# A change to a kernel

A Trainium2 kernel in raw Bass for eight cores. Each change is traced through the code before it is run; then its result is given, and at the end why.

## The inputs

The reference program's inputs, by name, type and shape, before any split over the cores:

~~~text
dense_ctx: float32 [1024, 16]
ids: int32 [1024, 39]
tbl_0: float32 [12500, 16]
tbl_1: float32 [125000, 16]
tbl_2: float32 [1250, 16]
tbl_3: float32 [1250, 16]
tbl_4: float32 [12500, 16]
tbl_5: float32 [1000, 16]
tbl_6: float32 [1250, 16]
tbl_7: float32 [12500, 16]
tbl_8: float32 [12500, 16]
tbl_9: float32 [125000, 16]
tbl_10: float32 [1250, 16]
tbl_11: float32 [12500, 16]
tbl_12: float32 [12500, 16]
tbl_13: float32 [125000, 16]
tbl_14: float32 [12500, 16]
tbl_15: float32 [1250, 16]
tbl_16: float32 [1250, 16]
tbl_17: float32 [1250, 16]
tbl_18: float32 [1000, 16]
tbl_19: float32 [1250, 16]
tbl_20: float32 [12500, 16]
tbl_21: float32 [12500, 16]
tbl_22: float32 [125000, 16]
tbl_23: float32 [125000, 16]
tbl_24: float32 [125000, 16]
tbl_25: float32 [1250, 16]
tbl_26: float32 [125000, 16]
tbl_27: float32 [125000, 16]
tbl_28: float32 [125000, 16]
tbl_29: float32 [1250, 16]
tbl_30: float32 [1250, 16]
tbl_31: float32 [1000, 16]
tbl_32: float32 [1250, 16]
tbl_33: float32 [125000, 16]
tbl_34: float32 [12500, 16]
tbl_35: float32 [1000, 16]
tbl_36: float32 [1250, 16]
tbl_37: float32 [12500, 16]
tbl_38: float32 [125000, 16]
W_top1: float32 [272, 512]
b_top1: float32 [512]
W_top2: float32 [512, 256]
b_top2: float32 [256]
W_top3: float32 [256, 1]
L0_rec_W0: float32 [1521, 128]
L0_rec_W1: float32 [4992, 128]
~~~

## The kernel

This version passes the check below. Parts that the changes do not touch are left out, as marked.

~~~python
import concourse.bass as bass
from concourse import mybir
from contextlib import ExitStack
import itertools
CORES = 8
BATCH, FIELDS, DIM, CIN = 1024 // CORES, 39, 16, 128
DENSE, HID1, HID2 = 16, 512, 256
P = 128
COLS = 512
CHUNK_B = COLS // DIM
CHUNKS = BATCH // CHUNK_B
BLOCKS = COLS // P
BLOCK_B = P // DIM
QUARTERS = 4
QROWS = P // QUARTERS
QB = QROWS // DIM
GW = FIELDS + 1
SPLIT = 3
ROWS = SPLIT * FIELDS
NEAR_J = 10
NEAR_P = 125
NEAR_W = NEAR_J * DIM + 1
NEAR = 17
NEAR_PER_BANK = COLS // NEAR_W
NEAR_BANKS = -(-NEAR // NEAR_PER_BANK)
NEAR_PIECES = [(0, 3), (3, 9), (9, 17)]
NEAR_RUNS = [(0, 1, 3), (1, 2, 3), (3, 2, 3), (5, 1, 2)]
FAR_GROUPS = [(17, 27), (27, 35), (35, 39)]
GROUPS = [(0, 9), (9, 17)] + FAR_GROUPS
SPLIT_STEPS = [(g, step) for g in range(len(GROUPS)) for step in range(2)]
REPS = 4
PRODUCTS = [(0, 1), (0, 2), (1, 2), (0, 3), (1, 3), (2, 3)]
FULL = len(PRODUCTS)
TILES = FULL + 1
HALF = P // 2
SEL_W = REPS * P + 2 * HALF + FIELDS
EMB_COL = REPS * P + 2 * HALF
TILE_ORDER = [(0, t) for t in range(FULL)] + [("pair", 0)] + [(1, t) for t in range(FULL)] + \
    [(2, t) for t in range(FULL)] + [("pair", 2)] + [(3, t) for t in range(FULL)]
REP_ORDER = [(0, r) for r in range(REPS)] + [("pair", 0, 0), ("pair", 0, 1)] + [(1, r) for r in range(REPS)] + \
    [(2, r) for r in range(REPS)] + [("pair", 2, 0), ("pair", 2, 1)] + [(3, r) for r in range(REPS)]
REP_BANKS = (4, 5)
DVE_KEPT = (0, 1)
PROD_SLOTS = 14
GRAM_BANKS = (2, 3, 6, 7)
WARM_SPLIT = 8
def field_rows():
    points = list(itertools.product(range(3), repeat=3))
    at = {x: i for i, x in enumerate(points)}
    directions = [v for v in points if any(v) and next(c for c in v if c) == 1]
    def direction(v):
        v = tuple(c % 3 for c in v)
        lead = next(c for c in v if c)
        return directions.index(tuple(c * lead % 3 for c in v))
    lines = set()
    for k, v in enumerate(directions):
        for x in points:
            on = [at[tuple((a + t * b) % 3 for a, b in zip(x, v))] for t in range(3)]
            lines.add(tuple(sorted(on)) + (len(points) + k,))
    for u, v in itertools.combinations(directions, 2):
        on = {direction(u), direction(v), direction([a + b for a, b in zip(u, v)]),
              direction([a + 2 * b for a, b in zip(u, v)])}
        lines.add(tuple(sorted(len(points) + k for k in on)))
    quads, triples = [], []
    for line in sorted(lines):
        on = [f for f in line if f < FIELDS]
        (quads if len(on) == 4 else triples).append(on)
    used = P - len(quads)
    quads += [on + on[0:1] for on in triples[:used]]
    squared = {on[0] for on in triples[:used]}
    left = [(f, f) for f in range(FIELDS) if f not in squared]
    left += [pair for on in triples[used:] for pair in itertools.combinations(on, 2)]
    assert len(quads) == P and len(left) <= HALF
    return quads, left
def tile_done(c, t):
    return TILE_ORDER.index((c, t)) + 1
def rep_done(*rep):
    return REP_ORDER.index(rep) + 1
def act_kept(*rep):
    return [x for x in REP_ORDER if x != DVE_KEPT].index(rep) + 1
def chunk_done(c):
    return max(tile_done(c, FULL - 1), tile_done("pair", c - c % 2))
def build(nc, a, tables, out):
    fp32, bf16, i32, i16 = mybir.dt.float32, mybir.dt.bfloat16, mybir.dt.int32, mybir.dt.int16
    ALU, ACT, AXIS = mybir.AluOpType, mybir.ActivationFunctionType, mybir.AxisListType
    M1, M2 = HID1 // P, HID2 // P
    ctx = ExitStack()
    with ctx:
        def sb(name, shape, dt=fp32):
            return ctx.enter_context(nc.sbuf_tensor(name, shape, dt))
        def sem(name):
            return ctx.enter_context(nc.semaphore(name))
# ... lines 93 to 96 left out
        wide_ids = sb("wide_ids_sb", [P, NEAR, BATCH], i16)
# ... lines 98 to 100 left out
        emb = sb("emb", [P, FIELDS, DIM])
        parts = sb("parts", [P, DIM, ROWS], bf16)
# ... lines 103 to 110 left out
        x1_t = sb("x1_t", [P, CHUNKS, BLOCKS, CIN])
        emb_t = sb("emb_t", [P, CHUNKS, BLOCKS, FIELDS])
        emb_diag = sb("emb_diag", [P, CHUNKS, BLOCKS, QB, GW])
        warm = sb("warm", [P, COLS], bf16)
        gram = sb("gram", [P, GW, BATCH])
        room = gram[:, :, :].rearrange("p m b -> p (m b)")
        near_sb = room[:, 0:NEAR * NEAR_W].rearrange("p (t w) -> p t w", w=NEAR_W)
# ... lines 118 to 122 left out
        sel_f = sb("sel_f", [ROWS, SEL_W])
        sel = sb("sel_b", [ROWS, SEL_W], bf16)
        id_f = sb("id_f", [P, P])
        id_b = sb("id_b", [P, P], bf16)
        mask = sb("mask", [P, QB])
        w0a = sb("w0a_sb", [P, TILES, CIN])
        w0b = sb("w0b_sb", [P, TILES, CIN])
        w0 = sb("w0", [P, TILES, CIN])
        w1_sb = sb("w1_sb", [P, FIELDS, CIN])
        wt1_z = sb("wt1_z", [P, 2, HID1])
        wt1_d = sb("wt1_d", [DENSE, HID1])
        dense_sb = sb("dense_sb", [DENSE, BATCH])
# ... lines 135 to 138 left out
        banks = ctx.enter_context(nc.psum_tensor("banks", [P, 8, COLS], fp32))
        def x1_t_ps(c, q):
            return banks[:, c % 2, q * CIN:(q + 1) * CIN]
        def rep_ps(*rep):
            return banks[:, REP_BANKS[REP_ORDER.index(rep) % 2], :]
        EMB_T_CHUNKS = [(0, 3), (3, 4)]
        def emb_t_ps(i):
            c0, c1 = EMB_T_CHUNKS[i]
            return banks[:, 2 + i, 0:(c1 - c0) * BLOCKS * FIELDS].rearrange("p (c q m) -> p c q m", q=BLOCKS, m=FIELDS)
        def gram_ps(g):
            return banks[:, GRAM_BANKS[g], 0:BLOCKS * QB * GW]
        HALF_D = DIM // 2
        COPIED = [slice(0, CHUNK_B), slice(CHUNK_B, 2 * CHUNK_B), slice(2 * CHUNK_B, BATCH)]
        def parts_ps(g):
            return banks[:, 2 + g, :].bitcast(bf16).rearrange("p (d b) -> p d b", b=P)
        def near_ps(bank, k):
            return banks[:, bank, 0:k * NEAR_W].rearrange("p (t w) -> p t w", w=NEAR_W)
        w0b_ps = [banks[:, 6, 0:COLS], banks[:, 7, 0:TILES * CIN - COLS]]
        w0_flat, w0a_flat, w0b_flat = (x[:, :, :].rearrange("p t o -> p (t o)") for x in (w0, w0a, w0b))
        W0_PIECES = [(0, COLS), (COLS, TILES * CIN)]
        z2_ps = banks[:, 2, 0:BATCH]
        def h1_ps(m):
            return banks[:, (0, 1, 4, 5)[m], 0:BATCH]
        def h2_ps(m):
            return banks[:, (3, 6)[m], 0:BATCH]
        y_ps = banks[0:1, 7, 0:BATCH]
        ids_loaded, wide_ids_loaded = sem("ids_loaded"), sem("wide_ids_loaded")
        near_loaded = [sem(f"near_loaded{i}") for i in range(len(NEAR_PIECES))]
        numbers_loaded, table_loaded = sem("numbers_loaded"), sem("table_loaded")
        sel_loaded, id_loaded, mask_loaded = sem("sel_loaded"), sem("id_loaded"), sem("mask_loaded")
        w0_loaded, w1_loaded, top_loaded = sem("w0_loaded"), sem("w1_loaded"), sem("top_loaded")
        y_stored = sem("y_stored")
        far_gathered = [sem(f"far_gathered{i}") for i in range(len(FAR_GROUPS))]
        ids_near_ready, warm_ready = sem("ids_near_ready"), sem("warm_ready")
        distance_ready, one_hot_ready = sem("distance_ready"), sem("one_hot_ready")
        near_picked = sem("near_picked")
        item_ready, item_mask_ready = sem("item_ready"), sem("item_mask_ready")
        masked_ready, near_done = sem("masked_ready"), sem("near_done")
        rounded, rest_split = sem("rounded"), sem("rest_split")
        sel_ready, id_ready, diag_ones = sem("sel_ready"), sem("id_ready"), sem("diag_ones")
        w0b_passed, w0_summed = sem("w0b_passed"), sem("w0_summed")
        parts_turned = sem("parts_turned")
        parts_t_act_ready, parts_t_dve_ready = sem("parts_t_act_ready"), sem("parts_t_dve_ready")
        rep_ready, kept_ready, kept_dve_ready = sem("rep_ready"), sem("kept_ready"), sem("kept_dve_ready")
        prod_ready, tile_added, x1_t_copied = sem("prod_ready"), sem("tile_added"), sem("x1_t_copied")
        emb_turned, emb_t_copied, diag_ready = sem("emb_turned"), sem("emb_t_copied"), sem("diag_ready")
        gram_ready, gram_copied, gram_dve_copied = sem("gram_ready"), sem("gram_copied"), sem("gram_dve_copied")
        z2_ready, z2_copied = sem("z2_ready"), sem("z2_copied")
# ... lines 187 to 189 left out
        def chunk_cols(c):
            return all_t[:, c * CHUNK_B:(c + 1) * CHUNK_B, :].rearrange("p b d -> p (b d)")
        def split_view(g):
            f0, f1 = GROUPS[g]
            part = [parts[:, :, s * FIELDS + f0:s * FIELDS + f1] for s in range(SPLIT)]
            return emb[:, f0:f1, :].rearrange("p f d -> p d f"), part
        def kept_rep(*rep):
            return kept_pair[:, rep[2], :] if rep[0] == "pair" else kept[:, rep[0] % 2, rep[1], :]
        def prod_of(c, t):
            return prod[:, TILE_ORDER.index((c, t)) % PROD_SLOTS, :]
        def wait_kept(engine, *rep):
            if rep == DVE_KEPT:
                engine.wait_ge(kept_dve_ready, 1)
            else:
                engine.wait_ge(kept_ready, act_kept(*rep))
        def wait_product(engine, c, t):
            engine.wait_ge(prod_ready, tile_done(c, t))
        def wait_far(engine, i):
            engine.wait_ge(far_gathered[i], 16 * (FAR_GROUPS[i][1] - FAR_GROUPS[i][0]))
        block = ctx.enter_context(nc.Block())
        @block.sync
        def _(sp):
            sp.dma_start(ids_sb[:, :], a["ids"]).then_inc(ids_loaded, 16)
            sp.dma_start(wide_ids[:, :, :], a["wide_ids"]).then_inc(wide_ids_loaded, 16)
            sp.dma_start(numbers_sb[:, :], a["numbers"]).then_inc(numbers_loaded, 16)
            for i, (f0, f1) in enumerate(NEAR_PIECES):
                sp.dma_start(near_sb[:, f0:f1, :], a["near"][:, f0:f1, :]).then_inc(near_loaded[i], 16)
            sp.dma_start(id_f[:, :], a["ident"]).then_inc(id_loaded, 16)
            sp.dma_start(w0a[:, :, :], a["w0a"]).then_inc(w0_loaded, 16)
            sp.dma_start(w0b[:, :, :], a["w0b"]).then_inc(w0_loaded, 16)
            sp.dma_start(sel_f[:, :], a["sel"]).then_inc(sel_loaded, 16)
            sp.dma_start(mask[:, :], a["block_mask"]).then_inc(mask_loaded, 16)
            wait_far(sp, 0)
            wait_far(sp, 1)
            wait_far(sp, 2)
            sp.dma_start(w1_sb[:, :, :], a["w1"]).then_inc(w1_loaded, 16)
            sp.dma_start(wt1_z[:, :, :], a["wt1"][0:2 * P, :].rearrange("(k p) n -> p k n", p=P)).then_inc(top_loaded, 16)
            sp.dma_start(wt1_d[:, :], a["wt1"][2 * P:2 * P + DENSE, :]).then_inc(top_loaded, 16)
            sp.dma_start(dense_sb[:, :], a["dense_t"]).then_inc(top_loaded, 16)
            sp.dma_start(wt2_sb[:, :, :], a["wt2"].rearrange("(k p) n -> p k n", p=P)).then_inc(top_loaded, 16)
            sp.dma_start(b1_sb[:, :], a["b1"]).then_inc(top_loaded, 16)
            sp.dma_start(b2_sb[:, :], a["b2"]).then_inc(top_loaded, 16)
            sp.dma_start(wt3_sb[:, :], a["wt3"]).then_inc(top_loaded, 16)
            sp.wait_ge(y_ready, 1)
            sp.dma_start(out.rearrange("b a -> a b"), y_sb[:, :]).then_inc(y_stored, 16)
            sp.wait_ge(y_stored, 16)
        @block.gpsimd
        def _(pool):
            pool.wait_ge(ids_loaded, 16)
            for i, (f0, f1) in enumerate(FAR_GROUPS):
                for f in range(f0, f1):
                    pool.indirect_dma_start(emb[:, f, :], None, tables[f - NEAR],
                                            bass.IndirectOffsetOnAxis(ap=ids_sb[:, f:f + 1], axis=0)
                                            ).then_inc(far_gathered[i], 16)
            pool.wait_ge(mask_loaded, 16)
            for c in range(CHUNKS):
                nc.gpsimd.tensor_copy(emb_diag[:, c, :, :, FIELDS],
                                      mask[:, None, :].broadcast_to([P, BLOCKS, QB])).then_inc(diag_ones, 1)
            for c in range(CHUNKS):
                pool.wait_ge(emb_t_copied, 1 if c < EMB_T_CHUNKS[0][1] else 2)
                nc.gpsimd.tensor_tensor(emb_diag[:, c, :, :, 0:FIELDS],
                                        emb_t[:, c, :, None, :].broadcast_to([P, BLOCKS, QB, FIELDS]),
                                        mask[:, None, :, None].broadcast_to([P, BLOCKS, QB, FIELDS]),
                                        ALU.mult).then_inc(diag_ready, 1)
        @block.vector
        def _(dve):
            def multiply(c, t):
                n = TILE_ORDER.index((c, t))
                if c == "pair":
                    r, s = ("pair", t, 0), ("pair", t, 1)
                else:
                    r, s = ((c, x) for x in PRODUCTS[t])
                wait_kept(dve, *r)
                wait_kept(dve, *s)
                if n >= PROD_SLOTS:
                    dve.wait_ge(tile_added, n - PROD_SLOTS + 1)
                nc.vector.tensor_tensor(prod_of(c, t), kept_rep(*r), kept_rep(*s), ALU.mult).then_inc(prod_ready, 1)
            def rest(g, step):
                e, part = split_view(g)
                dve.wait_ge(rounded, SPLIT_STEPS.index((g, step)) + 1)
                dst = e if step == 0 else part[2]
                nc.vector.tensor_tensor(dst, e, part[step], ALU.subtract).then_inc(rest_split, 1)
            def parts_copy(piece):
                dve.wait_ge(parts_turned, 2)
                b = COPIED[piece]
                nc.vector.tensor_copy(all_t[:, b, HALF_D:DIM],
                                      parts_ps(1)[0:ROWS, :, b].rearrange("p d b -> p b d")).then_inc(parts_t_dve_ready, 1)
            def add_w0(i):
                k0, k1 = W0_PIECES[i]
                dve.wait_ge(w0_loaded, 32)
                dve.wait_ge(w0b_passed, i + 1)
                nc.vector.tensor_tensor(w0_flat[:, k0:k1], w0a_flat[:, k0:k1], w0b_ps[i], ALU.add).then_inc(w0_summed, 1)
            def gram_copy(c, g):
                dve.wait_ge(gram_ready, c * QUARTERS + g + 1)
                b0 = c * CHUNK_B + g * BLOCK_B
                nc.vector.tensor_copy(gram[:, :, b0:b0 + BLOCK_B],
                                      gram_ps(g).rearrange("p (b m) -> p m b", m=GW)).then_inc(gram_dve_copied, 1)
            def near_hot(i):
                f0, f1 = NEAR_PIECES[i]
                dve.wait_ge(distance_ready, i + 1)
                nc.vector.tensor_scalar(one_hot[:, f0:f1, :], distance[:, f0:f1, :], NEAR_J / 2, None,
                                        ALU.is_lt).then_inc(one_hot_ready, 1)
            def near_item(n):
                bank0, count, k = NEAR_RUNS[n]
                f0, f1 = bank0 * NEAR_PER_BANK, bank0 * NEAR_PER_BANK + count * k
                first_rows = banks[:, bank0:bank0 + count, 0:k * NEAR_W].rearrange(
                    "p a (t w) -> p a t w", w=NEAR_W)[:, :, :, NEAR_W - 1]
                dve.wait_ge(near_picked, bank0 + count)
                nc.vector.tensor_tensor(item[:, f0:f1].rearrange("p (a t) -> p a t", t=k),
                                        ids_near[:, f0:f1].rearrange("p (a t) -> p a t", t=k), first_rows,
                                        ALU.subtract).then_inc(item_ready, 1)
            def near_item_mask(n):
                bank0, count, k = NEAR_RUNS[n]
                f0, f1 = bank0 * NEAR_PER_BANK, bank0 * NEAR_PER_BANK + count * k
                dve.wait_ge(item_ready, n + 1)
                nc.vector.tensor_tensor(item_mask[:, f0:f1, :],
                                        item[:, f0:f1, None].broadcast_to([P, f1 - f0, NEAR_J]),
                                        items_sb[:, None, :].broadcast_to([P, f1 - f0, NEAR_J]),
                                        ALU.is_equal).then_inc(item_mask_ready, 1)
            def near_mask(n, bank):
                k, b0 = NEAR_RUNS[n][2], bank * NEAR_PER_BANK
                rows = near_ps(bank, k)[:, :, 0:NEAR_J * DIM].rearrange("p t (j d) -> p t j d", d=DIM)
                dve.wait_ge(item_mask_ready, n + 1)
                nc.vector.tensor_tensor(masked[:, bank, 0:k, :, :], rows,
                                        item_mask[:, b0:b0 + k, :, None].broadcast_to([P, k, NEAR_J, DIM]),
                                        ALU.mult).then_inc(masked_ready, 1)
            def near_sum(n, bank):
                k, b0 = NEAR_RUNS[n][2], bank * NEAR_PER_BANK
                dve.wait_ge(masked_ready, bank + 1)
                nc.vector.tensor_reduce(emb[:, b0:b0 + k, :],
                                        masked[:, bank, 0:k, :, :].rearrange("p t j d -> p t d j"),
                                        AXIS.X, ALU.add).then_inc(near_done, 1)
# ... lines 322 to 329 left out
            near_item(0)
            near_item_mask(0)
            near_mask(0, 0)
            near_sum(0, 0)
            near_item(1)
            near_item_mask(1)
            near_mask(1, 1)
            near_mask(1, 2)
            near_sum(1, 1)
            near_sum(1, 2)
            near_item(2)
            near_item_mask(2)
            near_mask(2, 3)
            near_mask(2, 4)
            near_item(3)
            near_item_mask(3)
            near_mask(3, 5)
            rest(0, 0)
            near_sum(2, 3)
            near_sum(2, 4)
            near_sum(3, 5)
            rest(0, 1)
            for g in range(1, len(GROUPS)):
                rest(g, 0)
                rest(g, 1)
            parts_copy(0)
            add_w0(0)
            dve.wait_ge(rep_ready, rep_done(*DVE_KEPT))
            nc.vector.tensor_copy(kept_rep(*DVE_KEPT), rep_ps(*DVE_KEPT)).then_inc(kept_dve_ready, 1)
            multiply(0, 0)
            parts_copy(1)
            multiply(0, 1)
            multiply(0, 2)
            parts_copy(2)
            add_w0(1)
            for c, t in TILE_ORDER[3:]:
                multiply(c, t)
            gram_copy(CHUNKS - 1, 1)
            gram_copy(CHUNKS - 1, 3)
            for m in range(1, M1, 2):
                dve.wait_ge(h1_summed, m + 1)
                nc.vector.tensor_scalar(h1[:, m, :], h1_ps(m), b1_sb[:, m:m + 1], 0.0, ALU.add, ALU.max).then_inc(h1_dve, 1)
            dve.wait_ge(h2_summed, 2)
            nc.vector.tensor_scalar(h2[:, 1, :], h2_ps(1), b2_sb[:, 1:2], 0.0, ALU.add, ALU.max).then_inc(h2_dve, 1)
        @block.scalar
        def _(act):
            def keep(*rep):
                act.wait_ge(rep_ready, rep_done(*rep))
                if rep[0] in (2, 3):
                    wait_product(act, rep[0] - 2, FULL - 1)
                elif rep[0] == "pair" and rep[1]:
                    wait_product(act, "pair", 0)
                nc.scalar.copy(kept_rep(*rep), rep_ps(*rep)).then_inc(kept_ready, 1)
            def round_parts(g, step):
                e, part = split_view(g)
                if step:
                    act.wait_ge(rest_split, SPLIT_STEPS.index((g, 0)) + 1)
                nc.scalar.copy(part[step], e).then_inc(rounded, 1)
            def parts_copy(piece):
                act.wait_ge(parts_turned, 1)
                b = COPIED[piece]
                nc.scalar.copy(all_t[:, b, 0:HALF_D],
                               parts_ps(0)[0:ROWS, :, b].rearrange("p d b -> p b d")).then_inc(parts_t_act_ready, 1)
            def x1_t_copy(c):
                act.wait_ge(tile_added, chunk_done(c))
                nc.scalar.copy(x1_t[:, c, :, :].rearrange("p q o -> p (q o)"), banks[:, c % 2, :]).then_inc(x1_t_copied, 1)
            def emb_t_copy(i):
                c0, c1 = EMB_T_CHUNKS[i]
                act.wait_ge(emb_turned, i + 1)
                nc.scalar.copy(emb_t[:, c0:c1, :, :], emb_t_ps(i)).then_inc(emb_t_copied, 1)
            def gram_copy(c, g):
                act.wait_ge(gram_ready, c * QUARTERS + g + 1)
                b0 = c * CHUNK_B + g * BLOCK_B
                nc.scalar.copy(gram[:, :, b0:b0 + BLOCK_B],
                               gram_ps(g).rearrange("p (b m) -> p m b", m=GW)).then_inc(gram_copied, 1)
            act.wait_ge(warm_ready, 1)
            nc.scalar.activation(table_load[:, :], warm[0:1, 0:1], ACT.Abs).then_inc(table_loaded, 1)
            act.wait_ge(numbers_loaded, 16)
            act.wait_ge(wide_ids_loaded, 16)
            for f0, f1 in NEAR_PIECES:
                nc.scalar.activation(distance[:, f0:f1, :], wide_ids[:, f0:f1, :], ACT.Abs,
                                     bias=middle_sb).then_inc(distance_ready, 1)
            act.wait_ge(id_loaded, 16)
            nc.scalar.copy(id_b[:, :], id_f[:, :]).then_inc(id_ready, 1)
            act.wait_ge(near_done, 3)
            round_parts(0, 0)
            round_parts(0, 1)
            act.wait_ge(near_done, NEAR_BANKS)
            round_parts(1, 0)
            round_parts(1, 1)
            act.wait_ge(sel_loaded, 16)
            nc.scalar.copy(sel[:, :], sel_f[:, :]).then_inc(sel_ready, 1)
            for i in range(len(FAR_GROUPS)):
                wait_far(act, i)
                round_parts(2 + i, 0)
                round_parts(2 + i, 1)
            parts_copy(0)
            keep(0, 0)
            keep(0, 2)
            parts_copy(1)
            keep(0, 3)
            parts_copy(2)
            keep("pair", 0, 0)
# ... lines 433 to 454 left out
            for g in range(QUARTERS):
                gram_copy(2, g)
            x1_t_copy(3)
            gram_copy(3, 0)
            gram_copy(3, 2)
            act.wait_ge(z2_ready, 1)
            nc.scalar.copy(z2[:, :], z2_ps).then_inc(z2_copied, 1)
            for m in range(0, M1, 2):
                act.wait_ge(h1_summed, m + 1)
# ... lines 464 to 469 left out
        def _(pe):
            def turn_parts():
                for g in range(2):
                    for d in range(HALF_D):
                        mm = nc.tensor.transpose(parts_ps(g)[0:ROWS, d, :], parts[:, g * HALF_D + d, :], id_b[:, :])
                    mm.then_inc(parts_turned, 1)
            def bank_free(*rep):
                n = REP_ORDER.index(rep)
                if n >= 2:
                    wait_kept(pe, *REP_ORDER[n - 2])
            def replicate(c, r):
                bank_free(c, r)
                nc.tensor.matmul(rep_ps(c, r), sel[:, r * P:(r + 1) * P], chunk_cols(c),
                                 start=True, stop=True).then_inc(rep_ready, 1)
            def replicate_pair(c, r):
                bank_free("pair", c, r)
                col = REPS * P + r * HALF
                for i in range(2):
                    mm = nc.tensor.matmul(rep_ps("pair", c, r)[i * HALF:(i + 1) * HALF, :], sel[:, col:col + HALF],
                                          chunk_cols(c + i), start=True, stop=True)
                mm.then_inc(rep_ready, 1)
            def add_tile(c, t):
                pe.wait_ge(w0_summed, 1 if t * CIN < COLS else 2)
                wait_product(pe, c, t)
                if c == 2 and t == 0:
                    pe.wait_ge(x1_t_copied, 1)
                for q in range(BLOCKS):
                    mm = nc.tensor.matmul(x1_t_ps(c, q), prod_of(c, t)[:, q * P:(q + 1) * P], w0[:, t, :],
                                          start=(t == 0 and q == 0 and c % 2 == 0),
                                          stop=(t == FULL - 1 and q == BLOCKS - 1 and c % 2 == 1))
                mm.then_inc(tile_added, 1)
            def add_pair(c):
                pe.wait_ge(w0_summed, 2)
                wait_product(pe, "pair", c)
                if c:
                    pe.wait_ge(x1_t_copied, 2)
                for q in range(BLOCKS):
                    for i in range(2):
                        rows = slice(i * HALF, (i + 1) * HALF)
                        mm = nc.tensor.matmul(x1_t_ps(c + i, q), prod_of("pair", c)[rows, q * P:(q + 1) * P], w0[rows, FULL, :],
                                              start=(i == 1 and q == 0), stop=(i == 0 and q == BLOCKS - 1))
                mm.then_inc(tile_added, 1)
# ... lines 512 to 518 left out
            def gram_chunk(c):
                pe.wait_ge(x1_t_copied, c + 1)
                pe.wait_ge(diag_ready, c + 1)
                if c == 0:
                    pe.wait_ge(emb_t_copied, 2)
                    pe.wait_ge(w0_summed, 2)
                else:
                    pe.wait_ge(gram_copied, c * QUARTERS)
                for q in range(BLOCKS):
                    for g in range(QUARTERS):
                        rows = slice(g * QROWS, (g + 1) * QROWS)
                        mm = nc.tensor.matmul(gram_ps(g)[:, q * QB * GW:(q + 1) * QB * GW], x1_t[rows, c, q, :],
                                              emb_diag[rows, c, q, :, :].rearrange("p b m -> p (b m)"),
                                              start=True, stop=True)
                        if q == BLOCKS - 1:
                            mm.then_inc(gram_ready, 1)
            def dense_part(m):
                nc.tensor.matmul(h1_ps(m), wt1_d[:, m * P:(m + 1) * P], dense_sb[:, :], start=True, stop=False)
            def keep_warm(bank, count):
                for _ in range(count):
                    nc.tensor.matmul(banks[:, bank, :], warm[:, 0:P], warm[:, :], start=True, stop=True)
            for i, (f0, f1) in enumerate(NEAR_PIECES):
                pe.wait_ge(near_loaded[i], 16)
                pe.wait_ge(one_hot_ready, i + 1)
                for f in range(f0, f1):
                    bank, t = divmod(f, NEAR_PER_BANK)
                    mm = nc.tensor.matmul(banks[:, bank, t * NEAR_W:(t + 1) * NEAR_W], one_hot[:, f, :], near_sb[:, f, :],
                                          start=True, stop=True)
                    if f + 1 == NEAR or (f + 1) % NEAR_PER_BANK == 0:
                        mm.then_inc(near_picked, 1)
            pe.wait_ge(id_loaded, 16)
            pe.wait_ge(w0_loaded, 32)
            for i, (k0, k1) in enumerate(W0_PIECES):
                nc.tensor.matmul(w0b_ps[i], id_f[:, :], w0b_flat[:, k0:k1], start=True, stop=True).then_inc(w0b_passed, 1)
            wait_far(pe, 2)
            pe.wait_ge(warm_ready, 1)
            pe.wait_ge(near_done, NEAR_BANKS)
            keep_warm(4, WARM_SPLIT)
            pe.wait_ge(id_ready, 1)
            pe.wait_ge(rest_split, len(SPLIT_STEPS))
            turn_parts()
            pe.wait_ge(sel_ready, 1)
            pe.wait_ge(parts_t_act_ready, 1)
            pe.wait_ge(parts_t_dve_ready, 1)
# ... lines 563 to 612 left out
            add_tile(3, 4)
            add_tile(3, 5)
            pe.wait_ge(top_loaded, 7 * 16)
            for m in range(M1):
                if m == 1:
                    pe.wait_ge(x1_t_copied, CHUNKS)
                dense_part(m)
            gram_chunk(3)
            pe.wait_ge(gram_copied, CHUNKS * QUARTERS - 2)
            pe.wait_ge(gram_dve_copied, 2)
            pe.wait_ge(w1_loaded, 16)
            for m in range(FIELDS):
                mm = nc.tensor.matmul(z2_ps, w1_sb[:, m, :], gram[:, m, :], start=(m == 0), stop=(m == FIELDS - 1))
            mm.then_inc(z2_ready, 1)
            for m in range(M1):
                nc.tensor.matmul(h1_ps(m), wt1_z[:, 0, m * P:(m + 1) * P], gram[:, FIELDS, :], start=False, stop=False)
            pe.wait_ge(z2_copied, 1)
            for m in range(M1):
# ... lines 631 to 662 left out
def kernel(**inputs):
# ... lines 664 to 679 left out
    sel = np.zeros((ROWS, SEL_W), np.float32)
    for part in range(SPLIT):
# ... lines 682 to 693 left out
    w0 = inputs["L0_rec_W0"].reshape(FIELDS, FIELDS, CIN)[order][:, order].reshape(FIELDS * FIELDS, CIN)
    w0 = np.concatenate([w0, np.zeros((1, CIN), np.float32)])
    ab, ba = pair_rows(np, quads, left)
    w1 = inputs["L0_rec_W1"].reshape(FIELDS, CIN, CIN)[order]
    shared = {
        "near": near,
        "numbers": np.concatenate([middle, np.tile(np.arange(NEAR_J, dtype=np.float32), (P, 1))], axis=1),
# ... lines 701 to 711 left out
    for core in range(CORES):
# ... lines 713 to 718 left out
    ap = {n: nc.dram_tensor(n, x.shape, mybir.dt.from_np(x.dtype), kind="ExternalInput").ap()
          for n, x in maps[0].items()}
    out = nc.dram_tensor("y", (BATCH, 1), mybir.dt.float32, kind="ExternalOutput").ap()
# ... lines 722 to 725 left out
~~~

## The check

Each version is built for the chip and then run in the instruction-level simulator with its race detector on. The run must end, and the outputs must be finite and agree with the reference within bounds. A version can fail by a data race, a semaphore race, a deadlock, NaN or inf, wrong values, a read of memory that it has not written, or a refusal by the build. The simulator fills memory that was never written with NaN and refuses most reads of bytes that still belong to an earlier tile. The race detector takes semaphore waits and drains, with what follows from them, as order. Queue order serves between TensorE's matmuls and transposes, except in the row-tile case below; on another engine it does not order a compute instruction's write after an earlier compute instruction's read, whatever the distance. It also counts as data races, when nothing orders them, two engines on one PSUM bank and 32-partition quadrant, reads included; two matmuls from different row tiles of one tiling mode into one bank and quadrant; and two Pool instructions in which different Q7 cores both read or both write the same 16 partitions, the cores being counted from each operand's start partition. A wait on an engine's compute instruction covers its earlier compute instructions. Most reads of SBUF or PSUM bytes last written under another tensor's name are refused, padding included.

## Change 1, to the kernel above

~~~diff
--- before.py
+++ after.py
@@ -23,10 +23,12 @@
 NEAR = 17
 NEAR_PER_BANK = COLS // NEAR_W
 NEAR_BANKS = -(-NEAR // NEAR_PER_BANK)
-NEAR_PIECES = [(0, 3), (3, 9), (9, 17)]
-NEAR_RUNS = [(0, 1, 3), (1, 2, 3), (3, 2, 3), (5, 1, 2)]
-FAR_GROUPS = [(17, 27), (27, 35), (35, 39)]
-GROUPS = [(0, 9), (9, 17)] + FAR_GROUPS
+NEAR_PIECES = [(0, 6), (6, 12), (12, 17)]
+WIDE_PIECES = [(0, 6), (6, 17)]
+NEAR_RUNS = [(0, 2, 3, 1), (2, 2, 3, 2), (4, 1, 3, 3), (5, 1, 2, 3)]
+FAR_GROUPS = [(17, 27), (27, 34), (34, 36), (36, 39)]
+GROUPS = [(0, 9), (9, 17)] + FAR_GROUPS[:-1]
+LAST_GROUP = FAR_GROUPS[-1]
 SPLIT_STEPS = [(g, step) for g in range(len(GROUPS)) for step in range(2)]
 REPS = 4
 PRODUCTS = [(0, 1), (0, 2), (1, 2), (0, 3), (1, 3), (2, 3)]
@@ -40,10 +42,13 @@
 REP_ORDER = [(0, r) for r in range(REPS)] + [("pair", 0, 0), ("pair", 0, 1)] + [(1, r) for r in range(REPS)] + \
     [(2, r) for r in range(REPS)] + [("pair", 2, 0), ("pair", 2, 1)] + [(3, r) for r in range(REPS)]
 REP_BANKS = (4, 5)
-DVE_KEPT = (0, 1)
+PSUM_READ = (0, 1)
+KEEP_ORDER = [(0, 0), (0, 2), (0, 1)] + REP_ORDER[3:]
 PROD_SLOTS = 14
 GRAM_BANKS = (2, 3, 6, 7)
-WARM_SPLIT = 8
+LAST_GRAM_BANKS = (4, 5, 6, 7)
+LAST_GRAM = [(0, 14), (14, GW)]
+WARM_EARLY, WARM_LATE = 3, 5
 def field_rows():
     points = list(itertools.product(range(3), repeat=3))
     at = {x: i for i, x in enumerate(points)}
@@ -77,7 +82,7 @@
 def rep_done(*rep):
     return REP_ORDER.index(rep) + 1
 def act_kept(*rep):
-    return [x for x in REP_ORDER if x != DVE_KEPT].index(rep) + 1
+    return KEEP_ORDER.index(rep) + 1
 def chunk_done(c):
     return max(tile_done(c, FULL - 1), tile_done("pair", c - c % 2))
 def build(nc, a, tables, out):
@@ -111,7 +116,7 @@
         x1_t = sb("x1_t", [P, CHUNKS, BLOCKS, CIN])
         emb_t = sb("emb_t", [P, CHUNKS, BLOCKS, FIELDS])
         emb_diag = sb("emb_diag", [P, CHUNKS, BLOCKS, QB, GW])
-        warm = sb("warm", [P, COLS], bf16)
+        warm = sb("warm", [P, P])
         gram = sb("gram", [P, GW, BATCH])
         room = gram[:, :, :].rearrange("p m b -> p (m b)")
         near_sb = room[:, 0:NEAR * NEAR_W].rearrange("p (t w) -> p t w", w=NEAR_W)
@@ -145,24 +150,29 @@
         def emb_t_ps(i):
             c0, c1 = EMB_T_CHUNKS[i]
             return banks[:, 2 + i, 0:(c1 - c0) * BLOCKS * FIELDS].rearrange("p (c q m) -> p c q m", q=BLOCKS, m=FIELDS)
-        def gram_ps(g):
-            return banks[:, GRAM_BANKS[g], 0:BLOCKS * QB * GW]
+        def gram_ps(c, g):
+            bank = LAST_GRAM_BANKS[g] if c == CHUNKS - 1 else GRAM_BANKS[g]
+            return banks[:, bank, 0:BLOCKS * QB * GW]
+        def last_gram(half, i):
+            m0, m1 = LAST_GRAM[i]
+            b0 = (CHUNKS - 1) * CHUNK_B + 2 * half * BLOCK_B
+            bank = LAST_GRAM_BANKS[2 * half]
+            src = banks[:, bank:bank + 2, 0:BLOCKS * QB * GW].rearrange("p g (b m) -> p m g b", m=GW)[:, m0:m1, :, :]
+            return gram[:, m0:m1, b0:b0 + 2 * BLOCK_B].rearrange("p m (g b) -> p m g b", g=2), src
         HALF_D = DIM // 2
         COPIED = [slice(0, CHUNK_B), slice(CHUNK_B, 2 * CHUNK_B), slice(2 * CHUNK_B, BATCH)]
         def parts_ps(g):
             return banks[:, 2 + g, :].bitcast(bf16).rearrange("p (d b) -> p d b", b=P)
         def near_ps(bank, k):
             return banks[:, bank, 0:k * NEAR_W].rearrange("p (t w) -> p t w", w=NEAR_W)
-        w0b_ps = [banks[:, 6, 0:COLS], banks[:, 7, 0:TILES * CIN - COLS]]
-        w0_flat, w0a_flat, w0b_flat = (x[:, :, :].rearrange("p t o -> p (t o)") for x in (w0, w0a, w0b))
-        W0_PIECES = [(0, COLS), (COLS, TILES * CIN)]
         z2_ps = banks[:, 2, 0:BATCH]
         def h1_ps(m):
-            return banks[:, (0, 1, 4, 5)[m], 0:BATCH]
+            return banks[:, (0, 1, 3, 4)[m], 0:BATCH]
         def h2_ps(m):
-            return banks[:, (3, 6)[m], 0:BATCH]
+            return banks[:, (5, 6)[m], 0:BATCH]
         y_ps = banks[0:1, 7, 0:BATCH]
-        ids_loaded, wide_ids_loaded = sem("ids_loaded"), sem("wide_ids_loaded")
+        ids_loaded = sem("ids_loaded")
+        wide_ids_loaded = [sem(f"wide_ids_loaded{i}") for i in range(len(WIDE_PIECES))]
         near_loaded = [sem(f"near_loaded{i}") for i in range(len(NEAR_PIECES))]
         numbers_loaded, table_loaded = sem("numbers_loaded"), sem("table_loaded")
         sel_loaded, id_loaded, mask_loaded = sem("sel_loaded"), sem("id_loaded"), sem("mask_loaded")
@@ -174,12 +184,12 @@
         near_picked = sem("near_picked")
         item_ready, item_mask_ready = sem("item_ready"), sem("item_mask_ready")
         masked_ready, near_done = sem("masked_ready"), sem("near_done")
-        rounded, rest_split = sem("rounded"), sem("rest_split")
+        rounded, rest_split, last_split = sem("rounded"), sem("rest_split"), sem("last_split")
         sel_ready, id_ready, diag_ones = sem("sel_ready"), sem("id_ready"), sem("diag_ones")
-        w0b_passed, w0_summed = sem("w0b_passed"), sem("w0_summed")
+        w0_summed = sem("w0_summed")
         parts_turned = sem("parts_turned")
         parts_t_act_ready, parts_t_dve_ready = sem("parts_t_act_ready"), sem("parts_t_dve_ready")
-        rep_ready, kept_ready, kept_dve_ready = sem("rep_ready"), sem("kept_ready"), sem("kept_dve_ready")
+        rep_ready, kept_ready = sem("rep_ready"), sem("kept_ready")
         prod_ready, tile_added, x1_t_copied = sem("prod_ready"), sem("tile_added"), sem("x1_t_copied")
         emb_turned, emb_t_copied, diag_ready = sem("emb_turned"), sem("emb_t_copied"), sem("diag_ready")
         gram_ready, gram_copied, gram_dve_copied = sem("gram_ready"), sem("gram_copied"), sem("gram_dve_copied")
@@ -198,10 +208,7 @@
         def prod_of(c, t):
             return prod[:, TILE_ORDER.index((c, t)) % PROD_SLOTS, :]
         def wait_kept(engine, *rep):
-            if rep == DVE_KEPT:
-                engine.wait_ge(kept_dve_ready, 1)
-            else:
-                engine.wait_ge(kept_ready, act_kept(*rep))
+            engine.wait_ge(kept_ready, act_kept(*rep))
         def wait_product(engine, c, t):
             engine.wait_ge(prod_ready, tile_done(c, t))
         def wait_far(engine, i):
@@ -210,7 +217,6 @@
         @block.sync
         def _(sp):
             sp.dma_start(ids_sb[:, :], a["ids"]).then_inc(ids_loaded, 16)
-            sp.dma_start(wide_ids[:, :, :], a["wide_ids"]).then_inc(wide_ids_loaded, 16)
             sp.dma_start(numbers_sb[:, :], a["numbers"]).then_inc(numbers_loaded, 16)
             for i, (f0, f1) in enumerate(NEAR_PIECES):
                 sp.dma_start(near_sb[:, f0:f1, :], a["near"][:, f0:f1, :]).then_inc(near_loaded[i], 16)
@@ -219,9 +225,8 @@
             sp.dma_start(w0b[:, :, :], a["w0b"]).then_inc(w0_loaded, 16)
             sp.dma_start(sel_f[:, :], a["sel"]).then_inc(sel_loaded, 16)
             sp.dma_start(mask[:, :], a["block_mask"]).then_inc(mask_loaded, 16)
-            wait_far(sp, 0)
-            wait_far(sp, 1)
-            wait_far(sp, 2)
+            for i in range(len(FAR_GROUPS)):
+                wait_far(sp, i)
             sp.dma_start(w1_sb[:, :, :], a["w1"]).then_inc(w1_loaded, 16)
             sp.dma_start(wt1_z[:, :, :], a["wt1"][0:2 * P, :].rearrange("(k p) n -> p k n", p=P)).then_inc(top_loaded, 16)
             sp.dma_start(wt1_d[:, :], a["wt1"][2 * P:2 * P + DENSE, :]).then_inc(top_loaded, 16)
@@ -243,9 +248,6 @@
                                             ).then_inc(far_gathered[i], 16)
             pool.wait_ge(mask_loaded, 16)
             for c in range(CHUNKS):
-                nc.gpsimd.tensor_copy(emb_diag[:, c, :, :, FIELDS],
-                                      mask[:, None, :].broadcast_to([P, BLOCKS, QB])).then_inc(diag_ones, 1)
-            for c in range(CHUNKS):
                 pool.wait_ge(emb_t_copied, 1 if c < EMB_T_CHUNKS[0][1] else 2)
                 nc.gpsimd.tensor_tensor(emb_diag[:, c, :, :, 0:FIELDS],
                                         emb_t[:, c, :, None, :].broadcast_to([P, BLOCKS, QB, FIELDS]),
@@ -260,46 +262,59 @@
                 else:
                     r, s = ((c, x) for x in PRODUCTS[t])
                 wait_kept(dve, *r)
-                wait_kept(dve, *s)
+                if n == 0:
+                    dve.wait_ge(rep_ready, rep_done(*s))
+                else:
+                    wait_kept(dve, *s)
                 if n >= PROD_SLOTS:
                     dve.wait_ge(tile_added, n - PROD_SLOTS + 1)
-                nc.vector.tensor_tensor(prod_of(c, t), kept_rep(*r), kept_rep(*s), ALU.mult).then_inc(prod_ready, 1)
+                second = rep_ps(*s) if n == 0 else kept_rep(*s)
+                nc.vector.tensor_tensor(prod_of(c, t), kept_rep(*r), second, ALU.mult).then_inc(prod_ready, 1)
             def rest(g, step):
                 e, part = split_view(g)
                 dve.wait_ge(rounded, SPLIT_STEPS.index((g, step)) + 1)
                 dst = e if step == 0 else part[2]
                 nc.vector.tensor_tensor(dst, e, part[step], ALU.subtract).then_inc(rest_split, 1)
+            def split_last():
+                f0, f1 = LAST_GROUP
+                e = emb[:, f0:f1, :].rearrange("p f d -> p d f")
+                part = [parts[:, :, s * FIELDS + f0:s * FIELDS + f1] for s in range(SPLIT)]
+                wait_far(dve, len(FAR_GROUPS) - 1)
+                nc.vector.tensor_copy(part[0], e).then_inc(last_split, 1)
+                dve.wait_ge(last_split, 1)
+                nc.vector.tensor_tensor(e, e, part[0], ALU.subtract).then_inc(last_split, 1)
+                dve.wait_ge(last_split, 2)
+                nc.vector.tensor_copy(part[1], e).then_inc(last_split, 1)
+                dve.wait_ge(last_split, 3)
+                nc.vector.tensor_tensor(part[2], e, part[1], ALU.subtract).then_inc(last_split, 1)
             def parts_copy(piece):
                 dve.wait_ge(parts_turned, 2)
                 b = COPIED[piece]
                 nc.vector.tensor_copy(all_t[:, b, HALF_D:DIM],
                                       parts_ps(1)[0:ROWS, :, b].rearrange("p d b -> p b d")).then_inc(parts_t_dve_ready, 1)
-            def add_w0(i):
-                k0, k1 = W0_PIECES[i]
+            def add_w0():
                 dve.wait_ge(w0_loaded, 32)
-                dve.wait_ge(w0b_passed, i + 1)
-                nc.vector.tensor_tensor(w0_flat[:, k0:k1], w0a_flat[:, k0:k1], w0b_ps[i], ALU.add).then_inc(w0_summed, 1)
-            def gram_copy(c, g):
-                dve.wait_ge(gram_ready, c * QUARTERS + g + 1)
-                b0 = c * CHUNK_B + g * BLOCK_B
-                nc.vector.tensor_copy(gram[:, :, b0:b0 + BLOCK_B],
-                                      gram_ps(g).rearrange("p (b m) -> p m b", m=GW)).then_inc(gram_dve_copied, 1)
+                nc.vector.tensor_tensor(w0[:, :, :], w0a[:, :, :], w0b[:, :, :], ALU.add).then_inc(w0_summed, 1)
+            def last_gram_copy(i):
+                dve.wait_ge(gram_ready, CHUNKS * QUARTERS)
+                dst, src = last_gram(1, i)
+                nc.vector.tensor_copy(dst, src).then_inc(gram_dve_copied, 1)
             def near_hot(i):
                 f0, f1 = NEAR_PIECES[i]
                 dve.wait_ge(distance_ready, i + 1)
                 nc.vector.tensor_scalar(one_hot[:, f0:f1, :], distance[:, f0:f1, :], NEAR_J / 2, None,
                                         ALU.is_lt).then_inc(one_hot_ready, 1)
             def near_item(n):
-                bank0, count, k = NEAR_RUNS[n]
+                bank0, count, k, picked = NEAR_RUNS[n]
                 f0, f1 = bank0 * NEAR_PER_BANK, bank0 * NEAR_PER_BANK + count * k
                 first_rows = banks[:, bank0:bank0 + count, 0:k * NEAR_W].rearrange(
                     "p a (t w) -> p a t w", w=NEAR_W)[:, :, :, NEAR_W - 1]
-                dve.wait_ge(near_picked, bank0 + count)
+                dve.wait_ge(near_picked, picked)
                 nc.vector.tensor_tensor(item[:, f0:f1].rearrange("p (a t) -> p a t", t=k),
                                         ids_near[:, f0:f1].rearrange("p (a t) -> p a t", t=k), first_rows,
                                         ALU.subtract).then_inc(item_ready, 1)
             def near_item_mask(n):
-                bank0, count, k = NEAR_RUNS[n]
+                bank0, count, k = NEAR_RUNS[n][:3]
                 f0, f1 = bank0 * NEAR_PER_BANK, bank0 * NEAR_PER_BANK + count * k
                 dve.wait_ge(item_ready, n + 1)
                 nc.vector.tensor_tensor(item_mask[:, f0:f1, :],
@@ -330,42 +345,40 @@
             near_item(0)
             near_item_mask(0)
             near_mask(0, 0)
+            near_mask(0, 1)
             near_sum(0, 0)
+            near_sum(0, 1)
             near_item(1)
             near_item_mask(1)
-            near_mask(1, 1)
             near_mask(1, 2)
-            near_sum(1, 1)
+            near_mask(1, 3)
             near_sum(1, 2)
+            near_sum(1, 3)
             near_item(2)
+            near_item(3)
             near_item_mask(2)
-            near_mask(2, 3)
+            near_item_mask(3)
             near_mask(2, 4)
-            near_item(3)
-            near_item_mask(3)
             near_mask(3, 5)
             rest(0, 0)
-            near_sum(2, 3)
             near_sum(2, 4)
             near_sum(3, 5)
             rest(0, 1)
+            add_w0()
             for g in range(1, len(GROUPS)):
                 rest(g, 0)
                 rest(g, 1)
+            split_last()
             parts_copy(0)
-            add_w0(0)
-            dve.wait_ge(rep_ready, rep_done(*DVE_KEPT))
-            nc.vector.tensor_copy(kept_rep(*DVE_KEPT), rep_ps(*DVE_KEPT)).then_inc(kept_dve_ready, 1)
             multiply(0, 0)
             parts_copy(1)
             multiply(0, 1)
             multiply(0, 2)
             parts_copy(2)
-            add_w0(1)
             for c, t in TILE_ORDER[3:]:
                 multiply(c, t)
-            gram_copy(CHUNKS - 1, 1)
-            gram_copy(CHUNKS - 1, 3)
+            last_gram_copy(0)
+            last_gram_copy(1)
             for m in range(1, M1, 2):
                 dve.wait_ge(h1_summed, m + 1)
                 nc.vector.tensor_scalar(h1[:, m, :], h1_ps(m), b1_sb[:, m:m + 1], 0.0, ALU.add, ALU.max).then_inc(h1_dve, 1)
@@ -375,6 +388,8 @@
         def _(act):
             def keep(*rep):
                 act.wait_ge(rep_ready, rep_done(*rep))
+                if rep == PSUM_READ:
+                    wait_product(act, 0, 0)
                 if rep[0] in (2, 3):
                     wait_product(act, rep[0] - 2, FULL - 1)
                 elif rep[0] == "pair" and rep[1]:
@@ -401,31 +416,44 @@
                 act.wait_ge(gram_ready, c * QUARTERS + g + 1)
                 b0 = c * CHUNK_B + g * BLOCK_B
                 nc.scalar.copy(gram[:, :, b0:b0 + BLOCK_B],
-                               gram_ps(g).rearrange("p (b m) -> p m b", m=GW)).then_inc(gram_copied, 1)
+                               gram_ps(c, g).rearrange("p (b m) -> p m b", m=GW)).then_inc(gram_copied, 1)
+            def last_gram_copy(i):
+                act.wait_ge(gram_ready, CHUNKS * QUARTERS)
+                dst, src = last_gram(0, i)
+                nc.scalar.copy(dst, src).then_inc(gram_copied, 1)
+            for i, (f0, f1) in enumerate(WIDE_PIECES):
+                act.dma_start(wide_ids[:, f0:f1, :], a["wide_ids"][:, f0:f1, :]).then_inc(wide_ids_loaded[i], 16)
             act.wait_ge(warm_ready, 1)
             nc.scalar.activation(table_load[:, :], warm[0:1, 0:1], ACT.Abs).then_inc(table_loaded, 1)
             act.wait_ge(numbers_loaded, 16)
-            act.wait_ge(wide_ids_loaded, 16)
-            for f0, f1 in NEAR_PIECES:
+            act.wait_ge(wide_ids_loaded[0], 16)
+            for i, (f0, f1) in enumerate(NEAR_PIECES):
+                if i == 1:
+                    act.wait_ge(wide_ids_loaded[1], 16)
                 nc.scalar.activation(distance[:, f0:f1, :], wide_ids[:, f0:f1, :], ACT.Abs,
                                      bias=middle_sb).then_inc(distance_ready, 1)
             act.wait_ge(id_loaded, 16)
             nc.scalar.copy(id_b[:, :], id_f[:, :]).then_inc(id_ready, 1)
+            act.wait_ge(sel_loaded, 16)
+            nc.scalar.copy(sel[:, :], sel_f[:, :]).then_inc(sel_ready, 1)
+            act.wait_ge(mask_loaded, 16)
+            for c in range(CHUNKS):
+                nc.scalar.copy(emb_diag[:, c, :, :, FIELDS],
+                               mask[:, None, :].broadcast_to([P, BLOCKS, QB])).then_inc(diag_ones, 1)
             act.wait_ge(near_done, 3)
             round_parts(0, 0)
             round_parts(0, 1)
             act.wait_ge(near_done, NEAR_BANKS)
             round_parts(1, 0)
             round_parts(1, 1)
-            act.wait_ge(sel_loaded, 16)
-            nc.scalar.copy(sel[:, :], sel_f[:, :]).then_inc(sel_ready, 1)
-            for i in range(len(FAR_GROUPS)):
+            for i in range(len(FAR_GROUPS) - 1):
                 wait_far(act, i)
                 round_parts(2 + i, 0)
                 round_parts(2 + i, 1)
             parts_copy(0)
             keep(0, 0)
             keep(0, 2)
+            keep(0, 1)
             parts_copy(1)
             keep(0, 3)
             parts_copy(2)
@@ -455,8 +483,8 @@
             for g in range(QUARTERS):
                 gram_copy(2, g)
             x1_t_copy(3)
-            gram_copy(3, 0)
-            gram_copy(3, 2)
+            last_gram_copy(0)
+            last_gram_copy(1)
             act.wait_ge(z2_ready, 1)
             nc.scalar.copy(z2[:, :], z2_ps).then_inc(z2_copied, 1)
             for m in range(0, M1, 2):
@@ -489,7 +517,7 @@
                                           chunk_cols(c + i), start=True, stop=True)
                 mm.then_inc(rep_ready, 1)
             def add_tile(c, t):
-                pe.wait_ge(w0_summed, 1 if t * CIN < COLS else 2)
+                pe.wait_ge(w0_summed, 1)
                 wait_product(pe, c, t)
                 if c == 2 and t == 0:
                     pe.wait_ge(x1_t_copied, 1)
@@ -499,7 +527,7 @@
                                           stop=(t == FULL - 1 and q == BLOCKS - 1 and c % 2 == 1))
                 mm.then_inc(tile_added, 1)
             def add_pair(c):
-                pe.wait_ge(w0_summed, 2)
+                pe.wait_ge(w0_summed, 1)
                 wait_product(pe, "pair", c)
                 if c:
                     pe.wait_ge(x1_t_copied, 2)
@@ -521,13 +549,12 @@
                 pe.wait_ge(diag_ready, c + 1)
                 if c == 0:
                     pe.wait_ge(emb_t_copied, 2)
-                    pe.wait_ge(w0_summed, 2)
                 else:
                     pe.wait_ge(gram_copied, c * QUARTERS)
                 for q in range(BLOCKS):
                     for g in range(QUARTERS):
                         rows = slice(g * QROWS, (g + 1) * QROWS)
-                        mm = nc.tensor.matmul(gram_ps(g)[:, q * QB * GW:(q + 1) * QB * GW], x1_t[rows, c, q, :],
+                        mm = nc.tensor.matmul(gram_ps(c, g)[:, q * QB * GW:(q + 1) * QB * GW], x1_t[rows, c, q, :],
                                               emb_diag[rows, c, q, :, :].rearrange("p b m -> p (b m)"),
                                               start=True, stop=True)
                         if q == BLOCKS - 1:
@@ -535,8 +562,12 @@
             def dense_part(m):
                 nc.tensor.matmul(h1_ps(m), wt1_d[:, m * P:(m + 1) * P], dense_sb[:, :], start=True, stop=False)
             def keep_warm(bank, count):
+                zeros = warm[:, None, :].broadcast_to([P, BLOCKS, P])
                 for _ in range(count):
-                    nc.tensor.matmul(banks[:, bank, :], warm[:, 0:P], warm[:, :], start=True, stop=True)
+                    nc.tensor.matmul(banks[:, bank, :].rearrange("p (q n) -> p q n", q=BLOCKS), warm[:, :], zeros,
+                                     start=True, stop=True)
+            pe.wait_ge(warm_ready, 1)
+            keep_warm(6, WARM_EARLY)
             for i, (f0, f1) in enumerate(NEAR_PIECES):
                 pe.wait_ge(near_loaded[i], 16)
                 pe.wait_ge(one_hot_ready, i + 1)
@@ -544,18 +575,13 @@
                     bank, t = divmod(f, NEAR_PER_BANK)
                     mm = nc.tensor.matmul(banks[:, bank, t * NEAR_W:(t + 1) * NEAR_W], one_hot[:, f, :], near_sb[:, f, :],
                                           start=True, stop=True)
-                    if f + 1 == NEAR or (f + 1) % NEAR_PER_BANK == 0:
-                        mm.then_inc(near_picked, 1)
-            pe.wait_ge(id_loaded, 16)
-            pe.wait_ge(w0_loaded, 32)
-            for i, (k0, k1) in enumerate(W0_PIECES):
-                nc.tensor.matmul(w0b_ps[i], id_f[:, :], w0b_flat[:, k0:k1], start=True, stop=True).then_inc(w0b_passed, 1)
-            wait_far(pe, 2)
-            pe.wait_ge(warm_ready, 1)
+                mm.then_inc(near_picked, 1)
+            wait_far(pe, 1)
+            keep_warm(6, WARM_LATE)
+            pe.wait_ge(id_ready, 1)
             pe.wait_ge(near_done, NEAR_BANKS)
-            keep_warm(4, WARM_SPLIT)
-            pe.wait_ge(id_ready, 1)
             pe.wait_ge(rest_split, len(SPLIT_STEPS))
+            pe.wait_ge(last_split, 4)
             turn_parts()
             pe.wait_ge(sel_ready, 1)
             pe.wait_ge(parts_t_act_ready, 1)
@@ -613,17 +639,23 @@
             add_tile(3, 4)
             add_tile(3, 5)
             pe.wait_ge(top_loaded, 7 * 16)
-            for m in range(M1):
-                if m == 1:
-                    pe.wait_ge(x1_t_copied, CHUNKS)
-                dense_part(m)
+            pe.wait_ge(gram_copied, (CHUNKS - 1) * QUARTERS)
+            dense_part(0)
+            dense_part(2)
+            pe.wait_ge(x1_t_copied, CHUNKS)
+            dense_part(1)
+            wait_kept(pe, 3, REPS - 1)
             gram_chunk(3)
-            pe.wait_ge(gram_copied, CHUNKS * QUARTERS - 2)
-            pe.wait_ge(gram_dve_copied, 2)
+            pe.wait_ge(gram_copied, (CHUNKS - 1) * QUARTERS + 1)
+            pe.wait_ge(gram_dve_copied, 1)
             pe.wait_ge(w1_loaded, 16)
             for m in range(FIELDS):
+                if m == LAST_GRAM[1][0]:
+                    pe.wait_ge(gram_copied, (CHUNKS - 1) * QUARTERS + 2)
+                    pe.wait_ge(gram_dve_copied, 2)
                 mm = nc.tensor.matmul(z2_ps, w1_sb[:, m, :], gram[:, m, :], start=(m == 0), stop=(m == FIELDS - 1))
             mm.then_inc(z2_ready, 1)
+            dense_part(3)
             for m in range(M1):
                 nc.tensor.matmul(h1_ps(m), wt1_z[:, 0, m * P:(m + 1) * P], gram[:, FIELDS, :], start=False, stop=False)
             pe.wait_ge(z2_copied, 1)
~~~

### Trace

1. Hunks in order.
 - Constants: NEAR_PIECES becomes 6/6/5 fields, WIDE_PIECES is new, NEAR_RUNS gains a `picked` count, there are four far groups, and LAST_GROUP (36,39) leaves GROUPS.
 - DVE_KEPT gives way to PSUM_READ and KEEP_ORDER; LAST_GRAM_BANKS and LAST_GRAM are new.
 - `warm` becomes fp32 [128,128].
 - `gram_ps(c, g)` puts chunk 3 in banks 4-7; `last_gram` reads two banks; h1 uses banks 0,1,3,4 and h2 uses 5,6.
 - wide_ids loads from the scalar queue under two semaphores; last_split is added; w0b_passed and kept_dve_ready go.
 - The diag ones move from Pool to ACT.
 - `multiply(0,0)` reads PSUM; `split_last`, a one-piece `add_w0` and `last_gram_copy` are added.
 - Near runs are reordered; ACT copies sel earlier.
 - PE: new waits, warm matmuls in bank 6, reordered dense parts, a z2 loop with a wait in the middle.

2. Near picking. NEAR_W = 161, so three fields fit a bank and 17 fields take banks 0-5. `mm.then_inc(near_picked, 1)` now runs once per piece. Piece 0 fills banks 0,1 (count 1), piece 1 fills 2,3 (count 2), piece 2 fills 4 and 5 (count 3). NEAR_RUNS waits 1, 2, 3, 3 for exactly those banks. While DVE reads banks 0,1, PE writes 2,3: no shared bank. Items run 0,1,2,3, so `item_ready, n + 1` holds; masks run 0,1,2,3,4,5, so `masked_ready, bank + 1` holds; sums run in bank order, so ACT's `near_done, 3` means fields 0-8, just group 0. Closed.

3. wide_ids. Piece (0,6) needs fields 0-5, covered by `wide_ids_loaded[0]`; i = 1 waits the second semaphore for 6-16, and i = 2 follows it on ACT. Each semaphore has one DMA of 16, so no partial count can satisfy the wait. A plain DMA from the scalar queue is legal.

4. Splitting. GROUPS has 5 entries, so SPLIT_STEPS has 10. ACT's range(3) does groups 2,3,4 = (17,27),(27,34),(34,36); DVE does rest for 0 and 1-4, which makes 10. Fields 36-38 go to `split_last`. Is its in-place subtraction ordered after the copy that read `e`? `dve.wait_ge(last_split, 1)` orders it, and the waits for 2 and 3 order the later reads. PE waits `rest_split` 10 and `last_split` 4 before `turn_parts`; DVE's rest had waited for rounded 10, which covers the ACT parts. The arithmetic matches the other groups.

5. Removed w0 path. `add_w0` waits w0_loaded 32, the full sum of both DMAs, and increments once; `add_tile` and `add_pair` wait 1. Both inputs are SBUF at partition 0. PE no longer waits id_loaded, but `id_ready` comes from an ACT copy behind that wait, so any id_f use stays ordered. The dropped `w0_summed, 2` in gram_chunk(0) guarded banks 6,7 against DVE reads that no longer exist.

6. Warm matmuls. Stationary fp32 [128,128]; moving [128,4,128] with a zero step, 512 columns; output one full bank 6. Both operands are fp32. The memset of warm is left out; ACT's first activation already waits warm_ready before anything the near chain needs, so that write cannot depend on the near chain. Bank 6 is unread until gram chunk 0 overwrites it. No conflict.

7. Kept order and the PSUM product. Rep indices 0,1,2,3 use banks 4,5,4,5. `multiply(0,0)` waits kept_ready 1 and rep_ready 2, then reads bank 5. Does ACT or PE touch bank 5 meanwhile?
 - ACT runs keep(0,0) and keep(0,2) on bank 4; keep(0,1) waits `wait_product(act, 0, 0)`, so its bank 5 read follows DVE's.
 - PE's replicate(0,3) waits `act_kept(0,1)` = 3, the third ACT copy, hence after the product as well.
 - pair(0,0) on bank 4 waits kept(0,2) = 2; the next waits kept(0,3) = 4, matching KEEP_ORDER and ACT's printed order.
 - The tensor_tensor takes one PSUM input; the Trainium skill's PSUM page allows at most one.

8. Is there a cycle? keep(0,1) needs prod 1; that needs DVE parts_copy(0), kept 1 and rep 2. None needs ACT past keep(0,0), nor PE past replicate(0,1). keep(0,2) needs replicate(0,2), which needs kept 1. ACT's parts_copy(1) comes later, and `multiply(0,2)` waits kept 3. The PE sequence there is partly left out, but the old ACT order already required rep 3 before parts_copy(1). No cycle in the printed lines.

9. Diag ones. ACT writes column 39, Pool columns 0-38: disjoint. PE's gram_chunk waits `x1_t_copied, c + 1`, a later ACT instruction that covers the ones. Pool waits mask_loaded itself. The sel and mask DMAs stand before any SP wait, so ACT's earlier waits end.

10. Tail banks. Before dense_part(0) and dense_part(2), PE waits gram_copied 12. Those copies follow gram_chunk(2), which waited x1_t_copied 3, so bank 0 (chunk 2) has been read; bank 3 (chunk 2, quarter 1) has been copied. That wait also separates the row tiles on bank 3: gram g=1 at row 32 and dense at row 0. dense_part(1) on bank 1 waits x1_t_copied 4. Gram chunk 3 writes 4,5,6,7: 4 and 5 were last read by keeps through (3,3), closed by `wait_kept(pe, 3, REPS - 1)`; 6 and 7 are closed by gram_copied 12. Each row tile has its own bank.

11. last_gram. Half 0: banks 4,5, columns 96-111; half 1: banks 6,7, columns 112-127. The old columns were 96, 104, 112, 120 for g = 0..3: the same. Source dims are m step 1, g step 512, b step 40; destination m step 128 and 16 adjacent columns. Three free dims fit, and the Trainium skill's page on advanced details lets one instruction read several PSUM banks. Both engines wait gram_ready 16, so PE has stopped writing these banks; ACT and DVE hold different ones.

12. z2 loop. m = 0-13 needs gram_copied 13 and dve 1, the first piece of each. At m = 14 the waits are 14 and 2, covering 14-39 including column FIELDS. Bank 2 sees no other start between. Could dense_part(3) overwrite bank 4 while ACT reads it? It comes after the wait for 14. Its start precedes the start=False h1 matmuls. ACT copies z2 from bank 2 while PE writes 0,1,3,4. h2 in 5 and 6 and y in 7 follow both copies. Some tail matmuls are left out; h1 and h2 banks are disjoint.

13. Gram storage also holds near_sb under the same name. Writers wait gram_ready, after PE's near matmuls and its near_done wait, so old reads are ordered.

14. Weighing: no fault found. The riskiest new access is DVE's direct read of bank 5 in `multiply(0,0)`, closed by `wait_product(act, 0, 0)` together with PE's `bank_free` on kept 3. Left-out lines keep a small doubt. The forecast is a pass.

Verdict before the run: it passes the check (chance of passing: 90 in 100).

### Result

The version passed the check. It also gave the right result on a Trainium2 chip.

## Why change 1 passed

A near version failed with a data race:

~~~text
PsumBankConflict: PSUM bank conflict (core 0): DVE READ(banks) and the earlier Activation READ(banks) both use PSUM bank 5, partitions 0-31, and nothing orders them: the earlier instruction is Activation instruction #25 and engine DVE is only synchronized with Activation instructions through #24.
Prior Instruction I-390 : ACT TensorCopy wait:S[rep_ready]>=2 out=[dt.float32@kept_set+512:[[4096, 128], [1, 512]]] in=[dt.float32@banks_set+2560:[[4096, 128], [1, 512]]]  update:S[kept_ready]++1
[cut]
~~~

From that version to this one (the hunks that bear on the fault; 11 others are left out):

~~~diff
--- before.py
+++ after.py
@@ -44,8 +44,9 @@
 REP_BANKS = (4, 5)
 PSUM_READ = (0, 1)
+KEEP_ORDER = [(0, 0), (0, 2), (0, 1)] + REP_ORDER[3:]
 PROD_SLOTS = 14
 GRAM_BANKS = (2, 3, 6, 7)
 LAST_GRAM_BANKS = (4, 5, 6, 7)
-LAST_GRAM = [(0, 8), (8, 24), (24, 40)]
+LAST_GRAM = [(0, 14), (14, GW)]
 WARM_EARLY, WARM_LATE = 3, 5
 def field_rows():
@@ -81,4 +82,6 @@
 def rep_done(*rep):
     return REP_ORDER.index(rep) + 1
+def act_kept(*rep):
+    return KEEP_ORDER.index(rep) + 1
 def chunk_done(c):
     return max(tile_done(c, FULL - 1), tile_done("pair", c - c % 2))
@@ -207,5 +209,5 @@
             return prod[:, TILE_ORDER.index((c, t)) % PROD_SLOTS, :]
         def wait_kept(engine, *rep):
-            engine.wait_ge(kept_ready, rep_done(*rep))
+            engine.wait_ge(kept_ready, act_kept(*rep))
         def wait_product(engine, c, t):
             engine.wait_ge(prod_ready, tile_done(c, t))
@@ -391,4 +389,6 @@
             def keep(*rep):
                 act.wait_ge(rep_ready, rep_done(*rep))
+                if rep == PSUM_READ:
+                    wait_product(act, 0, 0)
                 if rep[0] in (2, 3):
                     wait_product(act, rep[0] - 2, FULL - 1)
@@ -455,6 +453,6 @@
             parts_copy(0)
             keep(0, 0)
+            keep(0, 2)
             keep(0, 1)
-            keep(0, 2)
             parts_copy(1)
             keep(0, 3)
@@ -508,6 +506,4 @@
                 if n >= 2:
                     wait_kept(pe, *REP_ORDER[n - 2])
-                    if REP_ORDER[n - 2] == PSUM_READ:
-                        wait_product(pe, 0, 0)
             def replicate(c, r):
                 bank_free(c, r)
~~~

The fragile place is PSUM bank 5. `multiply(0, 0)` takes `rep_ps(*s)` for rep (0,1) straight from that bank, and ACT's `keep(0, 1)` reads the same bank. Only `if rep == PSUM_READ: wait_product(act, 0, 0)` makes the ACT copy start after the DVE product. PE's `replicate(0, 3)` then waits for `act_kept(0, 1)` = 3, so its overwrite follows both reads.

The near version lacked that wait and ran `keep(0, 1)` directly after `keep(0, 0)`. Its message fits: the ACT copy waits `S[rep_ready]>=2`, reads `banks_set+2560` (5 × 512, bank 5) and writes `kept_set+512`. DVE knew Activation only through #24, likely `keep(0, 0)`; #25 is the copy of (0,1). The DVE read is likely `multiply(0, 0)`. The near version did put `wait_product(pe, 0, 0)` into `bank_free`, but that guarded only PE's write, not the two reads.

Running `keep(0, 2)` before `keep(0, 1)` changes the counts, and `KEEP_ORDER` with `act_kept` keeps them exact. The deciding rule, given by the check and by the Trainium skill's PSUM page, is that two engines' accesses to one bank and quadrant need order, reads included.

The trace in hindsight. The forecast was right. Step 7 decided it: it asked who else touches bank 5 and closed both ACT's read and PE's write with the lines that do so. The counts recount: 10 split steps, kept 3 for (0,1), kept 2 for (0,2), gram_copied 12, 13 and 14. Steps 6, 8 and 12 rested partly on left-out lines (the memset of `warm`, the PE sequence, the tail matmuls); the pass settles those doubts for the simulator, and the correct chip result agrees.

To carry over. When an engine starts reading a PSUM bank directly that another engine also copies out, look for a wait that orders the two reads themselves; a wait that holds back only the next matmul into that bank does not do so.
